# A change to a kernel

A Trainium2 kernel in Tile for eight cores. Each change is traced through the code before it is run; then its result is given, and at the end why.

## The inputs

From the reference program:

~~~python
kernel_name = 'mk_seq_preln_d1_jaxref_r4_123956'
~~~

The reference program's inputs, by name, type and shape, before any split over the cores:

~~~text
L0_attn_hidden_states: bfloat16 [2, 2048, 256]
L0_attn_Wq: bfloat16 [256, 256]
L0_attn_bq: bfloat16 [256]
L0_attn_Wqa: bfloat16 [256, 16]
L0_attn_bqa: bfloat16 [16]
L0_attn_Wk: bfloat16 [256, 256]
L0_attn_bk: bfloat16 [256]
L0_attn_Wka: bfloat16 [256, 16]
L0_attn_bka: bfloat16 [16]
L0_attn_Wt: bfloat16 [256, 256]
L0_attn_bt: bfloat16 [256]
L0_ffn_norm_weight: bfloat16 [256]
L0_ffn_router_w: bfloat16 [8, 256]
L0_ffn_sw1: bfloat16 [256, 1024]
L0_ffn_sb1: bfloat16 [1024]
L0_ffn_sw2: bfloat16 [1024, 256]
L0_ffn_sb2: bfloat16 [256]
L0_ffn_ew1: bfloat16 [8, 256, 1024]
L0_ffn_eb1: bfloat16 [8, 1024]
L0_ffn_ew2: bfloat16 [8, 1024, 256]
L0_ffn_eb2: bfloat16 [8, 256]
~~~

## The kernel

This version passes the check below.

~~~python
from contextlib import ExitStack
from concourse import mybir
from concourse.replica_groups import get_cc_xor_peer_info
import concourse.bass as bass
bf = mybir.dt.bfloat16
f32 = mybir.dt.float32
i16 = mybir.dt.int16
i32 = mybir.dt.int32
u32 = mybir.dt.uint32
ALU = mybir.AluOpType
ACT = mybir.ActivationFunctionType
AX = mybir.AxisListType
ENG = mybir.EngineType
def input_shard_spec():
    return {"L0_attn_hidden_states": ("core_a", ("core_b", "hbm"), None)}
def kernel(tc, ins, outs):
    nc = tc.nc
    out = outs[0]
    G = [list(range(8))]
    V, S, P, T = nc.vector, nc.scalar, nc.gpsimd, nc.tensor
    pid = V.partition_id()
    b4 = V.snap((pid // 4) * 4, min_val=0, max_val=4)
    x_in = ins["L0_attn_hidden_states"]
    def after(late, early):
        tc.add_manual_dep(late.ins, early.ins.name,
                          mybir.DependencyInfo(mybir.DependencyClass.Sync, mybir.DependencyReason.DATA), reason="pace")
    with ExitStack() as es:
        cp = es.enter_context(tc.sbuf_pool(name="const", bufs=1))
        wp = es.enter_context(tc.sbuf_pool(name="wts", bufs=1))
        sp = es.enter_context(tc.sbuf_pool(name="work", bufs=1))
        rp = es.enter_context(tc.sbuf_pool(name="rot", bufs=2))
        r4 = es.enter_context(tc.sbuf_pool(name="rot4", bufs=3))
        pacc = es.enter_context(tc.psum_pool(name="pacc", bufs=1))
        pmm = es.enter_context(tc.psum_pool(name="pmm", bufs=4))
        psm = es.enter_context(tc.psum_pool(name="psm", bufs=2))
        es.enter_context(tc.manual_schedule(engines={ENG.PE, ENG.SP, ENG.DVE, ENG.Activation, ENG.Pool}))
        def mm(shape, dt=f32):
            return pmm.tile(shape, dt, name="mm", tag="mm")
        def sm(shape, dt=f32):
            return psm.tile(shape, dt, name="sm", tag="sm")
        def wt(name, shape):
            return wp.tile(shape, bf, name=name)
        bj = cp.tile([128, 9], f32, name="bj")
        V.memset(bj[:], 0.0)
        V.tensor_copy(bj[:, 8:9], bj[:, bass.ds(b4, 1)])
        kd = "(k p) n -> p k n"
        xb = sp.tile([128, 4, 256], bf, name="xb")
        xsrc = x_in[0].rearrange("(p a) d -> p a d", a=4)
        Wq, Wk, Wt_ = wt("Wq", [128, 2, 256]), wt("Wk", [128, 2, 256]), wt("Wt", [128, 2, 256])
        Wqa, Wka = wt("Wqa", [128, 2, 16]), wt("Wka", [128, 2, 16])
        nc.sync.dma_start(out=xb[:, 0:2], in_=xsrc[:, 0:2])
        nc.scalar.dma_start(out=Wq[:], in_=ins["L0_attn_Wq"][:, :].rearrange(kd, p=128))
        nc.sync.dma_start(out=xb[:, 2:4], in_=xsrc[:, 2:4])
        nc.scalar.dma_start(out=Wqa[:], in_=ins["L0_attn_Wqa"][:, :].rearrange(kd, p=128))
        nc.sync.dma_start(out=Wk[:], in_=ins["L0_attn_Wk"][:, :].rearrange(kd, p=128))
        vecs = wt("vecs", [128, 4, 2])
        nc.sync.dma_start(out=Wka[:], in_=ins["L0_attn_Wka"][:, :].rearrange(kd, p=128))
        for i, n in enumerate(("L0_attn_bq", "L0_attn_bk", "L0_ffn_norm_weight", "L0_attn_bt")):
            nc.sync.dma_start(out=vecs[:, i], in_=ins[n][:].rearrange("(k p) -> p k", p=128))
        nc.sync.dma_start(out=Wt_[:], in_=ins["L0_attn_Wt"][:, :].rearrange(kd, p=128))
        rw, rows = wt("rw", [8, 256]), wt("rows", [1, 3, 256])
        nc.sync.dma_start(out=rw[:], in_=ins["L0_ffn_router_w"][:, :])
        for i, n in enumerate(("L0_attn_bq", "L0_attn_bt", "L0_ffn_sb2")):
            nc.sync.dma_start(out=rows[:, i], in_=ins[n][:].unsqueeze(0))
        sb1, eb1, eb2 = wt("sb1", [128, 8]), wt("eb1", [128, 8, 8]), wt("eb2", [8, 256])
        sw1, sw2 = wt("sw1", [128, 2, 1024]), wt("sw2", [128, 8, 256])
        w2r = "(p m) n -> p m n"
        ew1 = [wt(f"ew1_{e}", [128, 2, 1024]) for e in range(8)]
        ew2 = [wt(f"ew2_{e}", [128, 8, 256]) for e in range(8)]
        def load_big(t, src, gate):
            after(nc.sync.dma_start(out=t[:], in_=src), gate)
        def load_expert(e, which, gate):
            if which == 1:
                load_big(ew1[e], ins["L0_ffn_ew1"][e].rearrange(kd, p=128), gate)
            else:
                load_big(ew2[e], ins["L0_ffn_ew2"][e].rearrange(w2r, m=8), gate)
        onesb = cp.tile([128, 128], bf, name="onesb")
        P.memset(onesb[:], 1.0)
        identb = cp.tile([128, 128], bf, name="identb")
        P.affine_select(out=identb[:], in_=onesb[:], compare_op=ALU.is_equal, fill=0.0, base=0,
                        pattern=[[-1, 128]], channel_multiplier=1)
        cneg = cp.tile([128, 256], bf, name="cneg")
        P.memset(cneg[:], -1.0 / 256.0)
        Cm = cp.tile([128, 2, 256], bf, name="Cm")
        P.affine_select(out=Cm[:], in_=cneg[:].unsqueeze(1).to_broadcast([128, 2, 256]), compare_op=ALU.not_equal,
                        fill=255.0 / 256.0, base=0, pattern=[[128, 2], [-1, 256]], channel_multiplier=1)
        expo = cp.tile([128, 4], f32, name="expo")
        P.memset(expo[:], -0.5)
        onesf = cp.tile([128, 128], f32, name="onesf")
        P.memset(onesf[:], 1.0)
        warm = cp.tile([128, 1], f32, name="warm")
        S.activation(warm[:], onesb[:, 0:1], ACT.Exp)
        st = sp.tile([128, 4, 6], f32, name="st")
        mv = sp.tile([128, 4, 2], f32, name="mv")
        rs1 = sp.tile([128, 4], f32, name="rs1")
        xT = sp.tile([128, 2, 512], bf, name="xT")
        def tr_w(W):
            pt = mm([128, 2, 256], bf)
            for ki in range(2):
                for ko in range(2):
                    T.transpose(pt[:, ko, ki * 128:(ki + 1) * 128], W[:, ki, ko * 128:(ko + 1) * 128], identb[:])
            return pt
        def center(W, transposed):
            pt = mm([128, 2, 256])
            for j in range(2):
                for k in range(2):
                    if transposed:
                        T.matmul(pt[:, j], lhsT=W[:, k, j * 128:(j + 1) * 128], rhs=Cm[:, k], start=(k == 0), stop=(k == 1))
                    else:
                        T.matmul(pt[:, j], lhsT=Cm[:, k, j * 128:(j + 1) * 128], rhs=W[:, k], start=(k == 0), stop=(k == 1))
            return pt
        def wtile(name):
            return wp.tile([128, 2, 256], bf, name=name)
        def proj(Wc, a, pt):
            for k in range(2):
                T.matmul(pt[:], lhsT=xT[:, k, a * 128:(a + 1) * 128], rhs=Wc[:, k], start=(k == 0), stop=(k == 1))
        def stats(a):
            V.bn_stats(out=st[:, a], in_=xb[:, a])
            V.bn_aggr(out=mv[:, a], in_=st[:, a])
        def xT_half(h):
            pt = mm([128, 2, 256], bf)
            for a in range(2):
                for k in range(2):
                    T.transpose(pt[:, k, a * 128:(a + 1) * 128], xb[:, 2 * h + a, k * 128:(k + 1) * 128], identb[:])
            return pt
        def warm_pe(n):
            pt = mm([128, 128])
            for _ in range(n):
                T.matmul(pt[:], lhsT=onesb[:], rhs=onesb[:], start=True, stop=True)
        warm_pe(17)
        p0 = xT_half(0)
        S.copy(xT[:, :, 0:256], p0[:])
        pWqT = center(Wq, True)
        WqTc = wtile("WqTc")
        S.copy(WqTc[:], pWqT[:])
        p1 = xT_half(1)
        ve1 = sp.tile([128, 4], f32, name="ve1")
        def bn(a):
            V.bn_stats(out=st[:, a], in_=xb[:, a])
        def ag(a):
            V.bn_aggr(out=mv[:, a], in_=st[:, a])
        bn(0)
        bn(1)
        ag(0)
        bn(2)
        ag(1)
        bn(3)
        ag(2)
        ag(3)
        V.tensor_scalar(out=ve1[:], in0=mv[:, :, 1], scalar1=1e-5, scalar2=None, op0=ALU.add)
        P.tensor_tensor(out=rs1[:], in0=ve1[:], in1=expo[:], op=ALU.pow)
        V.tensor_copy(xT[:, :, 256:512], p1[:])
        hm0 = cp.tile([128, 2, 16], f32, name="hm0")
        hm = cp.tile([128, 2, 16], f32, name="hm")
        P.affine_select(out=hm0[:], in_=onesf[:, :32].rearrange("p (k h) -> p k h", k=2), compare_op=ALU.is_ge, fill=0.0, base=0,
                        pattern=[[128, 2], [-16, 16]], channel_multiplier=1)
        P.affine_select(out=hm[:], in_=hm0[:], compare_op=ALU.is_ge, fill=0.0, base=15,
                        pattern=[[-128, 2], [16, 16]], channel_multiplier=-1)
        warm_pe(3)
        pf = sm([128, 2, 16])
        for ki in range(2):
            for ko in range(2):
                T.matmul(pf[:, ki], lhsT=WqTc[:, ko, ki * 128:(ki + 1) * 128], rhs=Wqa[:, ko], start=(ko == 0), stop=(ko == 1))
        Wqq = sp.tile([128, 2, 16], bf, name="Wqq")
        V.tensor_scalar(out=Wqq[:], in0=pf[:], scalar1=0.25, scalar2=None, op0=ALU.mult)
        pWqc = center(Wq, False)
        Wqc = wtile("Wqc")
        S.copy(Wqc[:], pWqc[:])
        triu = cp.tile([128, 128], bf, name="triu")
        P.affine_select(out=triu[:], in_=onesb[:], compare_op=ALU.is_gt, fill=0.0, base=0,
                        pattern=[[1, 128]], channel_multiplier=-1)
        iot = cp.tile([128, 1024], i16, name="iot")
        P.iota(iot[:], pattern=[[1, 1024]], base=0, channel_multiplier=0)
        io8 = cp.tile([128, 8, 8], f32, name="io8")
        P.iota(io8[:], pattern=[[0, 8], [1, 8]], base=0, channel_multiplier=0, allow_small_or_imprecise_dtypes=True)
        def score_mm(LT, W):
            ps = sm([128, 4, 16])
            for a in range(4):
                for k in range(2):
                    T.matmul(ps[:, a], lhsT=LT[:, k, a * 128:(a + 1) * 128], rhs=W[:, k], start=(k == 0), stop=(k == 1))
            return ps
        def b4h(ap):
            return ap.unsqueeze(1).to_broadcast([128, 4, 16])
        def soft_max(ps, tag, fill1, fill2, fill3):
            sc = sp.tile([128, 4, 16], f32, name="sc" + tag)
            V.tensor_tensor(out=sc[:], in0=ps[:], in1=rs1[:].unsqueeze(2).to_broadcast([128, 4, 16]), op=ALU.mult)
            m16 = sp.tile([128, 16], bf, name="m16" + tag)
            V.tensor_reduce(out=m16[:], in_=sc[:].rearrange("p a h -> p h a"), axis=AX.X, op=ALU.max)
            pT = sm([16, 128], bf)
            T.transpose(pT[:], m16[:], identb[:])
            fill1()
            nm = sp.tile([16, 1], f32, name="nm" + tag)
            V.tensor_reduce(out=nm[:], in_=pT[:], axis=AX.X, op=ALU.max, negate=True)
            mb = sp.tile([16, 128], bf, name="mb" + tag)
            V.tensor_scalar(out=mb[:], in0=onesb[:16, :], scalar1=nm[:], scalar2=None, op0=ALU.mult)
            pa = sm([128, 2, 3, 16])
            T.matmul(pa[:, :, 2], lhsT=mb[:], rhs=identb[:16, :16].unsqueeze(1).to_broadcast([16, 2, 16]), start=True, stop=True)
            fill2()
            d = sp.tile([128, 4, 16], f32, name="d" + tag)
            V.tensor_tensor(out=d[:], in0=sc[:], in1=b4h(pa[:, 0, 2]), op=ALU.add)
            E = sp.tile([128, 4, 16], bf, name="E" + tag)
            S.activation(E[:], d[:], ACT.Exp)
            fill3()
            return E, pa
        def pool_send(E, pa, tok, tag):
            for j in range(2):
                for a in range(4):
                    T.matmul(pa[:, j, 0], lhsT=tok[:, a, j * 128:(j + 1) * 128], rhs=E[:, a], start=(a == 0), stop=(a == 3))
            for a in range(4):
                T.matmul(pa[:, :, 1], lhsT=onesb[:], rhs=E[:, a].unsqueeze(1).to_broadcast([128, 2, 16]), start=(a == 0), stop=(a == 3))
            t = sp.tile([128, 2, 3, 16], f32, name="t" + tag)
            V.tensor_tensor(out=t[:], in0=pa[:], in1=hm[:].unsqueeze(2).to_broadcast([128, 2, 3, 16]), op=ALU.mult)
            pay = sp.tile([128, 6], f32, name="pay" + tag)
            V.tensor_reduce(out=pay[:], in_=t[:].rearrange("p k j h -> p (k j) h"), axis=AX.X, op=ALU.add)
            al = sp.tile([128, 8, 6], f32, name="al" + tag)
            with tc.collective(replica_groups=G, shared_outs=[al[:]], sems=1) as cc:
                (recv,) = cc.sems
                inc = cc.remote_dma_broadcast_einops(al[:], pay[:], remote_sem=recv, repeat="R p f -> S p R f")
                cc.wait_inc(recv, inc, acquire=[al[:]])
            return al
        def combine(al, tag):
            my = al[:, bass.ds(b4, 4), :].rearrange("p r (k j) -> p r k j", k=2)
            M = sp.tile([128, 2], f32, name="M" + tag)
            first = V.tensor_reduce(out=M[:], in_=my[:, :, :, 2].rearrange("p r k -> p k r"), axis=AX.X, op=ALU.min)
            F = sp.tile([128, 4, 2], f32, name="F" + tag)
            V.tensor_tensor(out=F[:], in0=M[:].unsqueeze(1).to_broadcast([128, 4, 2]), in1=my[:, :, :, 2], op=ALU.subtract)
            F2 = sp.tile([128, 4, 2], f32, name="F2" + tag)
            S.activation(F2[:], F[:], ACT.Exp)
            W = sp.tile([128, 4, 2, 2], f32, name="W" + tag)
            V.tensor_tensor(out=W[:], in0=my[:, :, :, 0:2], in1=F2[:].unsqueeze(3).to_broadcast([128, 4, 2, 2]), op=ALU.mult)
            R = sp.tile([128, 2, 2], f32, name="R" + tag)
            V.tensor_reduce(out=R[:], in_=W[:].rearrange("p r k j -> p k j r"), axis=AX.X, op=ALU.add)
            pr = sp.tile([128, 2], f32, name="pr" + tag)
            ri = sp.tile([128, 2], f32, name="ri" + tag)
            V.reciprocal(ri[:], R[:, :, 1])
            V.tensor_tensor(out=pr[:], in0=R[:, :, 0], in1=ri[:], op=ALU.mult)
            return pr, first
        Qt = sp.tile([128, 4, 256], bf, name="Qt")
        Kt = sp.tile([128, 4, 256], bf, name="Kt")
        Wkc = wtile("Wkc")
        def evac_tok(eng, dst, a, pt):
            if eng is S:
                S.activation(dst[:, a], pt[:], ACT.Copy, scale=rs1[:, a:a + 1])
            else:
                V.tensor_scalar(out=dst[:, a], in0=pt[:], scalar1=rs1[:, a:a + 1], scalar2=None, op0=ALU.mult)
        ps = score_mm(xT, Wqq)
        def tok_tile(Wc, dst, a, eng):
            pt = mm([128, 256])
            proj(Wc, a, pt)
            return lambda: evac_tok(eng, dst, a, pt)
        def fills(Wc, dst):
            late = []
            def f1():
                tok_tile(Wc, dst, 0, S)()
            def f2():
                late.append(tok_tile(Wc, dst, 1, S))
                late.append(tok_tile(Wc, dst, 2, V))
                late.append(tok_tile(Wc, dst, 3, S))
            def f3():
                for f in late:
                    f()
            return f1, f2, f3
        Eq, paq = soft_max(ps, "q", *fills(Wqc, Qt))
        alq = pool_send(Eq, paq, Qt, "q")
        pWkc = center(Wk, False)
        S.copy(Wkc[:], pWkc[:])
        vecf = cp.tile([128, 4, 2], f32, name="vecf")
        V.tensor_copy(vecf[:], vecs[:])
        Wka25 = sp.tile([128, 2, 16], f32, name="Wka25")
        V.tensor_scalar(out=Wka25[:], in0=Wka[:], scalar1=0.25, scalar2=None, op0=ALU.mult)
        Wkab = sp.tile([128, 2, 16], f32, name="Wkab")
        V.tensor_tensor(out=Wkab[:], in0=Wka25[:], in1=vecf[:, 0].unsqueeze(2).to_broadcast([128, 2, 16]), op=ALU.mult)
        kT = sp.tile([128, 2, 512], bf, name="kT")
        for j in range(2):
            pt = mm([128, 512])
            for k in range(2):
                T.matmul(pt[:], lhsT=Wkc[:, k, j * 128:(j + 1) * 128], rhs=xT[:, k], start=(k == 0), stop=(k == 1))
            (S.copy if j == 0 else V.tensor_copy)(kT[:, j], pt[:])
        pr1, g1 = combine(alq, "q")
        after(nc.sync.dma_start(out=sb1[:], in_=ins["L0_ffn_sb1"][:].rearrange("(p m) -> p m", m=8)), g1)
        after(nc.sync.dma_start(out=eb2[:], in_=ins["L0_ffn_eb2"][:, :]), g1)
        load_big(sw1, ins["L0_ffn_sw1"][:, :].rearrange(kd, p=128), g1)
        load_big(sw2, ins["L0_ffn_sw2"][:, :].rearrange(w2r, m=8), g1)
        Wa = sp.tile([128, 2, 16], bf, name="Wa")
        for k in range(2):
            V.scalar_tensor_tensor(out=Wa[:, k], in0=Wka25[:, k], scalar=pr1[:, k:k + 1], in1=Wkab[:, k], op0=ALU.mult, op1=ALU.add)
        qT = sp.tile([128, 2, 512], bf, name="qT")
        for k in range(2):
            pt = mm([128, 512], bf)
            for a in range(4):
                T.transpose(pt[:, a * 128:(a + 1) * 128], Qt[:, a, k * 128:(k + 1) * 128], identb[:])
            S.activation(qT[:, k], pt[:], ACT.Identity, bias=vecf[:, 0, k:k + 1])
        warm_pe(8)
        ps = score_mm(kT, Wa)
        pq = sp.tile([128, 2], f32, name="pq")
        V.tensor_tensor(out=pq[:], in0=pr1[:], in1=vecf[:, 0], op=ALU.add)
        x1p = [pacc.tile([128, 2, 256], f32, name=f"x1p{h}") for h in range(2)]
        def x1(a):
            return x1p[a // 2][:, a % 2]
        def acc_mm(a, lhsT, rhs, start=False, stop=False):
            T.matmul(x1(a), lhsT=lhsT, rhs=rhs, start=start, stop=stop, skip_group_check=True)
        Ek, pak = soft_max(ps, "k", *fills(Wkc, Kt))
        alk = pool_send(Ek, pak, Kt, "k")
        sb1f = cp.tile([128, 8], f32, name="sb1f")
        P.tensor_copy(sb1f[:], sb1[:])
        eoS = []
        for i in range(2):
            t = sp.tile([128, 2, 512], bf, name=f"eoS{i}")
            P.memset(t[:], 0.0)
            eoS.append(t)
        ev = sp.tile([128, 4, 7, 256], bf, name="ev")
        P.memset(ev[:], 0.0)
        WqT, WtT = wtile("WqT"), wtile("WtT")
        p = tr_w(Wt_)
        S.copy(WtT[:], p[:])
        prw = sm([128, 2, 8], bf)
        for k in range(2):
            T.transpose(prw[:, k], rw[:, k * 128:(k + 1) * 128], identb[:8, :8])
        Rf = sp.tile([128, 2, 8], f32, name="Rf")
        V.tensor_tensor(out=Rf[:], in0=prw[:], in1=vecf[:, 2].unsqueeze(2).to_broadcast([128, 2, 8]), op=ALU.mult)
        def split(dst, src):
            V.tensor_copy(dst[:, :, 0:8], src)
            V.tensor_tensor(out=dst[:, :, 8:16], in0=src, in1=dst[:, :, 0:8], op=ALU.subtract)
        RH = sp.tile([128, 2, 16], bf, name="RH")
        split(RH, Rf[:])
        for a in range(4):
            acc_mm(a, identb[:], xb[:, a], start=(a % 2 == 0))
            acc_mm(a, identb[:], Qt[:, a])
            for i in range(2):
                acc_mm(a, onesb[0:1, :], rows[:, i])
        p = tr_w(Wq)
        def hl_mm(dst, l0, l1, W):
            for i, (k, o) in enumerate(((0, 0), (1, 0), (0, 8), (1, 8))):
                T.matmul(dst, lhsT=(l0, l1)[k], rhs=W[:, k, o:o + 8], start=(i == 0), stop=(i == 3))
        pwr = sm([128, 2, 8])
        for j in range(2):
            hl_mm(pwr[:, j], WtT[:, 0, j * 128:(j + 1) * 128], WtT[:, 1, j * 128:(j + 1) * 128], RH)
        warm_pe(8)
        def s48(name):
            return sp.tile([128, 4, 8], f32, name=name)
        def s4(name):
            return sp.tile([128, 4], f32, name=name)
        def bc(ap):
            return ap.unsqueeze(2).to_broadcast([128, 4, 8])
        def be(ap):
            return ap.unsqueeze(1).to_broadcast([128, 4, 8])
        pr2, g2 = combine(alk, "k")
        S.copy(WqT[:], p[:])
        load_expert(0, 1, g2)
        after(nc.sync.dma_start(out=eb1[:], in_=ins["L0_ffn_eb1"][:, :].rearrange("e (p m) -> p e m", m=8)), g2)
        load_expert(0, 2, g2)
        for e in range(1, 8):
            load_expert(e, 1, g2)
            load_expert(e, 2, g2)
        pk = sp.tile([128, 2], f32, name="pk")
        for k in range(2):
            V.tensor_scalar(out=pk[:, k:k + 1], in0=pr2[:, k:k + 1], scalar1=vecf[:, 1, k:k + 1], scalar2=pq[:, k:k + 1],
                            op0=ALU.add, op1=ALU.mult)
        Wts = sp.tile([128, 2, 256], bf, name="Wts")
        for k in range(2):
            V.tensor_scalar(out=Wts[:, k], in0=Wt_[:, k], scalar1=pk[:, k:k + 1], scalar2=None, op0=ALU.mult)
        WtR = sp.tile([128, 2, 8], f32, name="WtR")
        V.tensor_copy(WtR[:], pwr[:])
        bqb = sp.tile([128, 2, 128], bf, name="bqb")
        btb = sp.tile([128, 2, 128], bf, name="btb")
        for k in range(2):
            V.tensor_scalar(out=bqb[:, k], in0=onesb[:], scalar1=vecf[:, 0, k:k + 1], scalar2=None, op0=ALU.mult)
            V.tensor_scalar(out=btb[:, k], in0=onesb[:], scalar1=vecf[:, 3, k:k + 1], scalar2=None, op0=ALU.mult)
        RHm = sp.tile([128, 2, 8], f32, name="RHm")
        for k in range(2):
            V.scalar_tensor_tensor(out=RHm[:, k], in0=WtR[:, k], scalar=pk[:, k:k + 1], in1=Rf[:, k], op0=ALU.mult, op1=ALU.add)
        RM = sp.tile([128, 2, 16], bf, name="RM")
        def x1_tile(a):
            for k in range(2):
                acc_mm(a, qT[:, k, a * 128:(a + 1) * 128], Wts[:, k], stop=(k == 1))
        for a in range(4):
            x1_tile(a)
        st2 = sp.tile([128, 4, 6], f32, name="st2")
        mv2 = sp.tile([128, 4, 2], f32, name="mv2")
        fr, nb2, ve2 = s4("fr"), s4("nb2"), s4("ve2")
        hh = sp.tile([128, 4, 256], bf, name="hh")
        nT = sp.tile([128, 2, 512], bf, name="nT")
        def bn2(a):
            V.bn_stats(out=st2[:, a], in_=x1(a))
        def ag2(a):
            V.bn_aggr(out=mv2[:, a], in_=st2[:, a])
        def pow2(h):
            hs = slice(2 * h, 2 * h + 2)
            V.tensor_scalar(out=ve2[:, hs], in0=mv2[:, hs, 1], scalar1=1.0 + 1e-8, scalar2=1e-13, op0=ALU.mult, op1=ALU.add)
            P.tensor_tensor(out=fr[:, hs], in0=ve2[:, hs], in1=expo[:, hs], op=ALU.pow)
        def ln2_apply(h):
            hs = slice(2 * h, 2 * h + 2)
            V.scalar_tensor_tensor(out=nb2[:, hs], in0=mv2[:, hs, 0], scalar=-1.0, in1=fr[:, hs], op0=ALU.mult, op1=ALU.mult)
            a = 2 * h
            V.tensor_scalar(out=hh[:, a], in0=x1(a), scalar1=mv2[:, a, 0:1], scalar2=fr[:, a:a + 1],
                            op0=ALU.subtract, op1=ALU.mult)
            a = 2 * h + 1
            S.activation(hh[:, a], x1(a), ACT.Identity, scale=fr[:, a:a + 1], bias=nb2[:, a:a + 1])
            pt = mm([128, 2, 256], bf)
            for a in range(2):
                for k in range(2):
                    T.transpose(pt[:, k, a * 128:(a + 1) * 128], hh[:, 2 * h + a, k * 128:(k + 1) * 128], identb[:])
            return pt
        def ln2_evac(h, pt):
            V.tensor_scalar(out=nT[:, 0, h * 256:(h + 1) * 256], in0=pt[:, 0], scalar1=vecf[:, 2, 0:1], scalar2=None, op0=ALU.mult)
            S.activation(nT[:, 1, h * 256:(h + 1) * 256], pt[:, 1], ACT.Copy, scale=vecf[:, 2, 1:2])
        bn2(0)
        bn2(1)
        ag2(0)
        ag2(1)
        split(RM, RHm[:])
        pow2(0)
        bn2(2)
        bn2(3)
        ag2(2)
        ag2(3)
        pow2(1)
        pb = sm([128, 6, 8])
        for a in range(4):
            sl = slice(a * 128, (a + 1) * 128)
            hl_mm(pb[:, a], xT[:, 0, sl], xT[:, 1, sl], RH)
        hl_mm(pb[:, 4], onesb[:], onesb[:], RH)
        hl_mm(pb[:, 5], btb[:, 0], btb[:, 1], RH)
        pg_ = sm([128, 3, 8])
        for j in range(2):
            hl_mm(pg_[:, j], WqT[:, 0, j * 128:(j + 1) * 128], WqT[:, 1, j * 128:(j + 1) * 128], RM)
        hl_mm(pg_[:, 2], bqb[:, 0], bqb[:, 1], RM)
        GM = sp.tile([128, 2, 16], bf, name="GM")
        csb = sp.tile([128, 2, 8], f32, name="csb")
        base = s48("base")
        pt0 = ln2_apply(0)
        split(GM, pg_[:, 0:2])
        V.tensor_copy(csb[:], pb[:, 4:6])
        V.tensor_tensor(out=base[:], in0=pb[:, 0:4], in1=be(csb[:, 1]), op=ALU.add)
        V.tensor_tensor(out=base[:], in0=base[:], in1=be(pg_[:, 2]), op=ALU.add)
        pt1 = ln2_apply(1)
        ln2_evac(0, pt0)
        pl = sm([128, 5, 8])
        hl_mm(pl[:, 4], onesb[:], onesb[:], GM)
        for a in range(4):
            sl = slice(a * 128, (a + 1) * 128)
            hl_mm(pl[:, a], xT[:, 0, sl], xT[:, 1, sl], GM)
        ln2_evac(1, pt1)
        lg, lgm, lm2, cg = s48("lg"), s48("lgm"), s48("lm2"), sp.tile([128, 8], f32, name="cg")
        V.tensor_copy(cg[:], pl[:, 4])
        V.tensor_tensor(out=lm2[:], in0=be(csb[:, 0]), in1=bc(mv2[:, :, 0]), op=ALU.mult)
        V.tensor_tensor(out=lgm[:], in0=be(cg[:]), in1=bc(mv[:, :, 0]), op=ALU.mult)
        V.tensor_tensor(out=lm2[:], in0=base[:], in1=lm2[:], op=ALU.subtract)
        V.tensor_tensor(out=lg[:], in0=pl[:, 0:4], in1=lgm[:], op=ALU.subtract)
        V.tensor_tensor(out=lg[:], in0=lg[:], in1=bc(rs1[:]), op=ALU.mult)
        V.tensor_tensor(out=lg[:], in0=lg[:], in1=lm2[:], op=ALU.add)
        V.tensor_tensor(out=lg[:], in0=lg[:], in1=bc(fr[:]), op=ALU.mult)
        gsh = rp.tile([128, 8, 512], bf, name="gsh", tag="g")
        def shared1(m, eng):
            ph = mm([128, 512])
            for k in range(2):
                T.matmul(ph[:], lhsT=sw1[:, k, m::8], rhs=nT[:, k], start=(k == 0), stop=(k == 1))
            if eng is S:
                S.activation(gsh[:, m], ph[:], ACT.Relu, bias=sb1f[:, m:m + 1])
            else:
                V.tensor_scalar(out=gsh[:, m], in0=ph[:], scalar1=sb1f[:, m:m + 1], scalar2=0.0, op0=ALU.add, op1=ALU.max)
        def shared2(a):
            for m in range(8):
                acc_mm(a, gsh[:, m, a * 128:(a + 1) * 128], sw2[:, m])
            acc_mm(a, onesb[0:1, :], rows[:, 2])
        for m in range(3):
            shared1(m, S)
        ex, pr = s48("ex"), s48("pr")
        S.activation(ex[:], lg[:], ACT.Exp, scale=-1.0)
        V.tensor_scalar(out=ex[:], in0=ex[:], scalar1=1.0, scalar2=None, op0=ALU.add)
        V.reciprocal(pr[:], ex[:])
        mx8 = s48("mx8")
        ix8 = sp.tile([128, 4, 8], u32, name="ix8")
        for a in range(4):
            V.max(out=mx8[:, a], in_=pr[:, a])
        for a in range(4):
            V.max_index(out=ix8[:, a], in_max=mx8[:, a], in_values=pr[:, a])
        ixf = sp.tile([128, 4, 2], f32, name="ixf")
        V.tensor_copy(ixf[:], ix8[:, :, 0:2])
        oh = sp.tile([128, 4, 2, 8], f32, name="oh")
        V.tensor_tensor(out=oh[:], in0=io8[:].rearrange("p (a t) e -> p a t e", a=4),
                        in1=ixf[:].unsqueeze(3).to_broadcast([128, 4, 2, 8]), op=ALU.is_equal)
        mask = sp.tile([128, 4, 8], bf, name="mask")
        V.tensor_tensor(out=mask[:], in0=oh[:, :, 0], in1=oh[:, :, 1], op=ALU.add)
        for m in range(3, 8):
            shared1(m, S)
        pe2 = sm([128, 2, 8], bf)
        for k in range(2):
            T.transpose(pe2[:, k], eb2[:, k * 128:(k + 1) * 128], identb[:8, :8])
        eb2T = sp.tile([128, 2, 8], f32, name="eb2T")
        prk = sm([128, 5, 8])
        for a in range(4):
            T.matmul(prk[:, 4], lhsT=onesb[:], rhs=mask[:, a], start=(a == 0), stop=(a == 3))
        for a in range(4):
            for j in range(a + 1):
                T.matmul(prk[:, a], lhsT=(triu[:] if j == a else onesb[:]), rhs=mask[:, j], start=(j == 0), stop=(j == a))
        mb_, rk = s48("mb_"), s48("rk")
        V.tensor_scalar(out=mb_[:], in0=mask[:], scalar1=1024.0, scalar2=-1024.0, op0=ALU.mult, op1=ALU.add)
        ci = sp.tile([1, 8], i32, name="ci")
        V.tensor_scalar(out=ci[:], in0=prk[0:1, 4], scalar1=1.0, scalar2=512.0, op0=ALU.max, op1=ALU.min)
        V.tensor_tensor(out=rk[:], in0=prk[:, 0:4], in1=mb_[:], op=ALU.add)
        cnt = sp.tile([128, 8], f32, name="cnt")
        V.tensor_copy(cnt[:], prk[:, 4])
        rank = s48("rank")
        V.tensor_copy(rank[:], prk[:, 0:4])
        V.tensor_copy(eb2T[:], pe2[:])
        eb1f = cp.tile([128, 8, 8], f32, name="eb1f")
        P.tensor_copy(eb1f[:], eb1[:])
        shared2(0)
        inc_ = sp.tile([128, 8], f32, name="inc_")
        V.tensor_tensor_scan(out=inc_[:], data0=onesf[:, :8], data1=cnt[:], initial=0.0, op0=ALU.mult, op1=ALU.add)
        off = sp.tile([128, 8], f32, name="off")
        V.tensor_tensor(out=off[:], in0=inc_[:], in1=cnt[:], op=ALU.subtract)
        oi = sp.tile([1, 8], i32, name="oi")
        V.tensor_copy(oi[:], off[0:1, :])
        why = "counts are clamped to 1..512 and offsets are prefix sums of the 1024 picks"
        _, n_e = nc.values_load_multi_w_load_instructions(ci[0:1, :], engines=[ENG.PE, ENG.Activation, ENG.DVE], min_val=0, max_val=512,
                                                          skip_runtime_bounds_check_because=why)
        sh = {}
        for nm, eng in (("T", T), ("S", S), ("V", V)):
            sh[nm] = [eng.shape_register(e) for e in range(8)]
            for q in range(2):
                eng.move_shape(sh[nm][4 * q:4 * q + 4], [[(1, n_e[e])] for e in range(4 * q, 4 * q + 4)])
        def dyn(nm, e, ap):
            return ap.shape_from_register(sh[nm][e])
        xga = {}
        Pes = {}
        def build(e):
            Pe = rp.tile([128, 4, 512], bf, name="Pe")
            for a in range(4):
                V.tensor_scalar(out=dyn("V", e, Pe[:, a]), in0=dyn("V", e, iot[:, 0:512]), scalar1=rk[:, a, e:e + 1], scalar2=None, op0=ALU.is_equal)
            Pes[e] = Pe
        def gather(e):
            xga[e] = r4.tile([128, 2, 512], bf, name="xga")
            for k in range(2):
                pg = mm([128, 512])
                for a in range(4):
                    T.matmul(dyn("T", e, pg[:]), lhsT=hh[:, a, k * 128:(k + 1) * 128], rhs=dyn("T", e, Pes[e][:, a]), start=(a == 0), stop=(a == 3))
                S.activation(dyn("S", e, xga[e][:, k]), dyn("S", e, pg[:]), ACT.Copy, scale=vecf[:, 2, k:k + 1])
        build(0)
        shared2(1)
        gather(0)
        build(1)
        shared2(2)
        gather(1)
        shared2(3)
        _, o_e = nc.values_load_multi_w_load_instructions(oi[0:1, :], engines=[ENG.DVE], min_val=0, max_val=1024,
                                                          skip_runtime_bounds_check_because=why)
        V.tensor_tensor(out=rank[:], in0=rank[:], in1=be(off[:]), op=ALU.add)
        pos, wgt = [], []
        den = s4("den")
        V.tensor_tensor(out=den[:], in0=mx8[:, :, 0], in1=mx8[:, :, 1], op=ALU.add)
        V.tensor_scalar(out=den[:], in0=den[:], scalar1=1e-6, scalar2=None, op0=ALU.add)
        V.reciprocal(den[:], den[:])
        for i in range(2):
            t = s48(f"gp{i}")
            V.tensor_tensor(out=t[:], in0=rank[:], in1=oh[:, :, i], op=ALU.mult)
            p_ = s4(f"pos{i}")
            V.tensor_reduce(out=p_[:], in_=t[:], axis=AX.X, op=ALU.add)
            w_ = s4(f"w{i}")
            V.tensor_tensor(out=w_[:], in0=mx8[:, :, i], in1=den[:], op=ALU.mult)
            pos.append(p_)
            wgt.append(w_)
        Pw = sp.tile([128, 4, 1024], bf, name="Pw")
        Sm = sp.tile([128, 8, 512], bf, name="Sm")
        def onehots(a):
            t1 = r4.tile([128, 1024], bf, name="t1")
            t2 = r4.tile([128, 1024], bf, name="t2")
            V.tensor_scalar(out=t1[:], in0=iot[:], scalar1=pos[0][:, a:a + 1], scalar2=wgt[0][:, a:a + 1], op0=ALU.is_equal, op1=ALU.mult)
            V.tensor_scalar(out=t2[:], in0=iot[:], scalar1=pos[1][:, a:a + 1], scalar2=wgt[1][:, a:a + 1], op0=ALU.is_equal, op1=ALU.mult)
            P.tensor_tensor(out=Pw[:, a], in0=t1[:], in1=t2[:], op=ALU.add)
        def sm_block(j, copy):
            pt = mm([128, 512], bf)
            for a in range(4):
                T.transpose(pt[:, a * 128:(a + 1) * 128], Pw[:, a, j * 128:(j + 1) * 128], identb[:])
            copy(Sm[:, j], pt[:])
        eoT = sp.tile([128, 2, 1536], bf, name="eoT")
        gs = {}
        def stage1(e):
            g = rp.tile([128, 8, 512], bf, name="g")
            for m in range(8):
                ph = mm([128, 512])
                for k in range(2):
                    T.matmul(dyn("T", e, ph[:]), lhsT=ew1[e][:, k, m::8], rhs=dyn("T", e, xga[e][:, k]), start=(k == 0), stop=(k == 1))
                if m % 2 == 0:
                    S.activation(dyn("S", e, g[:, m]), dyn("S", e, ph[:]), ACT.Relu, bias=eb1f[:, e, m:m + 1])
                else:
                    V.tensor_scalar(out=dyn("V", e, g[:, m]), in0=dyn("V", e, ph[:]), scalar1=eb1f[:, e, m:m + 1], scalar2=0.0, op0=ALU.add, op1=ALU.max)
            gs[e] = g
        def stage2(e):
            for k in range(2):
                po = sm([128, 512])
                for m in range(8):
                    T.matmul(dyn("T", e, po[:]), lhsT=ew2[e][:, m, k * 128:(k + 1) * 128], rhs=dyn("T", e, gs[e][:, m]), start=(m == 0), stop=(m == 7))
                S.activation(dyn("S", e, eoS[e % 2][:, k]), dyn("S", e, po[:]), ACT.Identity, bias=eb2T[:, k, e:e + 1])
            V.tensor_copy(eoT[:, :, bass.ds(o_e[e], 512)], eoS[e % 2][:])
        build(2)
        for a in range(4):
            onehots(a)
        for e in range(8):
            stage1(e)
            if e + 2 < 8:
                gather(e + 2)
            if e + 3 < 8:
                build(e + 3)
            if e:
                stage2(e - 1)
            for j in {4: (0, 1), 5: (2, 3), 6: (4, 5), 7: (6, 7)}.get(e, ()):
                sm_block(j, V.tensor_copy if j % 2 else S.copy)
        stage2(7)
        eo = sp.tile([128, 8, 256], bf, name="eo", tag="f4")
        for j in range(8):
            pt = mm([128, 256], bf)
            for k in range(2):
                T.transpose(pt[:, k * 128:(k + 1) * 128], eoT[:, k, j * 128:(j + 1) * 128], identb[:])
            (V.tensor_copy if j % 2 else S.copy)(eo[:, j], pt[:])
        of = out[:].flatten_outer_dims().rearrange("(r p a) d -> p r a d", r=8, p=128)
        order = (0, 2, 1, 3)
        obs = {}
        for a in order:
            for j in range(8):
                acc_mm(a, Sm[:, j, a * 128:(a + 1) * 128], eo[:, j], stop=(j == 7))
            ob = sp.tile([128, 256], bf, name=f"ob{a}")
            (V.tensor_copy if a % 2 else S.copy)(ob[:], x1(a))
            obs[a] = ob
        with tc.collective(replica_groups=G, shared_outs=[ev[:]], sems=4) as cc:
            for arm in tc.SwitchCoreId([ENG.Pool]):
                r = arm.logical % 8
                node, first = arm.node_id_4, arm.logical % 128 - r
                if r == 0:
                    cc.wait_entry_barrier(synchronizes=[ev[:]])
                    n = sum(get_cc_xor_peer_info(first + q, q, node_id_4=node).peer_dma_mask.bit_count() for q in range(1, 8))
                    for a in order:
                        cc.wait_inc(cc.sems[a], n, acquire=[ev[:, a]])
                else:
                    to = get_cc_xor_peer_info(first + r, r, node_id_4=node)
                    for a in order:
                        cc.remote_dma(ev[:, a, r - 1], obs[a][:], remote_sem=cc.sems[a], pid=to.peer_pid,
                                      routing_id=to.peer_routing_id, dma_engine_mask=to.peer_dma_mask)
        for a in order:
            nc.sync.dma_start(out=of[:, 0, a], in_=obs[a][:])
            nc.sync.dma_start(out=of[:, 1:8, a], in_=ev[:, a])
~~~

## The check

Each version is built for the chip and then run in the instruction-level simulator with its race detector on. The run must end, and the outputs must be finite and agree with the reference within bounds. A version can fail by a data race, a semaphore race, a deadlock, NaN or inf, wrong values, a read of memory that it has not written, or a refusal by the build. The simulator fills memory that was never written with NaN and refuses most reads of bytes that still belong to an earlier tile. Tile gives a tile its slot at its first write; tiles of one tag take their slots in the order in which the code first writes them, while other ready work may be reordered; a deadlock over slots is found when the kernel is built. The race detector takes semaphore waits and drains, with what follows from them, as order. Queue order serves between TensorE's matmuls and transposes, except in the row-tile case below; on another engine it does not order a compute instruction's write after an earlier compute instruction's read, whatever the distance. It also counts as data races, when nothing orders them, two engines on one PSUM bank and 32-partition quadrant, reads included; two matmuls from different row tiles of one tiling mode into one bank and quadrant; and two Pool instructions in which different Q7 cores both read or both write the same 16 partitions, the cores being counted from each operand's start partition. A wait on an engine's compute instruction covers its earlier compute instructions. Most reads of SBUF or PSUM bytes last written under another tensor's name are refused, padding included.

## Change 1, to the kernel above

~~~diff
--- before.py
+++ after.py
@@ -58,10 +58,11 @@
         for i, n in enumerate(("L0_attn_bq", "L0_attn_bk", "L0_ffn_norm_weight", "L0_attn_bt")):
             nc.sync.dma_start(out=vecs[:, i], in_=ins[n][:].rearrange("(k p) -> p k", p=128))
         nc.sync.dma_start(out=Wt_[:], in_=ins["L0_attn_Wt"][:, :].rearrange(kd, p=128))
-        rw, rows = wt("rw", [8, 256]), wt("rows", [1, 3, 256])
+        rw, rows, sb2r = wt("rw", [8, 256]), wt("rows", [2, 256]), wt("sb2r", [1, 256])
         nc.sync.dma_start(out=rw[:], in_=ins["L0_ffn_router_w"][:, :])
-        for i, n in enumerate(("L0_attn_bq", "L0_attn_bt", "L0_ffn_sb2")):
-            nc.sync.dma_start(out=rows[:, i], in_=ins[n][:].unsqueeze(0))
+        for i, n in enumerate(("L0_attn_bq", "L0_attn_bt")):
+            nc.sync.dma_start(out=rows[i:i + 1, :], in_=ins[n][:].unsqueeze(0))
+        nc.sync.dma_start(out=sb2r[:], in_=ins["L0_ffn_sb2"][:].unsqueeze(0))
         sb1, eb1, eb2 = wt("sb1", [128, 8]), wt("eb1", [128, 8, 8]), wt("eb2", [8, 256])
         sw1, sw2 = wt("sw1", [128, 2, 1024]), wt("sw2", [128, 8, 256])
         w2r = "(p m) n -> p m n"
@@ -218,7 +219,7 @@
                 inc = cc.remote_dma_broadcast_einops(al[:], pay[:], remote_sem=recv, repeat="R p f -> S p R f")
                 cc.wait_inc(recv, inc, acquire=[al[:]])
             return al
-        def combine(al, tag):
+        def combine(al, tag, scale=None):
             my = al[:, bass.ds(b4, 4), :].rearrange("p r (k j) -> p r k j", k=2)
             M = sp.tile([128, 2], f32, name="M" + tag)
             first = V.tensor_reduce(out=M[:], in_=my[:, :, :, 2].rearrange("p r k -> p k r"), axis=AX.X, op=ALU.min)
@@ -233,7 +234,13 @@
             pr = sp.tile([128, 2], f32, name="pr" + tag)
             ri = sp.tile([128, 2], f32, name="ri" + tag)
             V.reciprocal(ri[:], R[:, :, 1])
-            V.tensor_tensor(out=pr[:], in0=R[:, :, 0], in1=ri[:], op=ALU.mult)
+            num = R[:, :, 0]
+            if scale is not None:
+                u = sp.tile([128, 2], f32, name="u" + tag)
+                V.tensor_tensor(out=u[:], in0=num, in1=scale[:], op=ALU.mult)
+                num = u[:]
+            pr = sp.tile([128, 2], f32, name="pr" + tag)
+            V.tensor_tensor(out=pr[:], in0=num, in1=ri[:], op=ALU.mult)
             return pr, first
         Qt = sp.tile([128, 4, 256], bf, name="Qt")
         Kt = sp.tile([128, 4, 256], bf, name="Kt")
@@ -244,26 +251,24 @@
             else:
                 V.tensor_scalar(out=dst[:, a], in0=pt[:], scalar1=rs1[:, a:a + 1], scalar2=None, op0=ALU.mult)
         ps = score_mm(xT, Wqq)
+        pWkc = center(Wk, False)
+        S.copy(Wkc[:], pWkc[:])
         def tok_tile(Wc, dst, a, eng):
             pt = mm([128, 256])
             proj(Wc, a, pt)
             return lambda: evac_tok(eng, dst, a, pt)
-        def fills(Wc, dst):
-            late = []
-            def f1():
-                tok_tile(Wc, dst, 0, S)()
-            def f2():
-                late.append(tok_tile(Wc, dst, 1, S))
-                late.append(tok_tile(Wc, dst, 2, V))
-                late.append(tok_tile(Wc, dst, 3, S))
-            def f3():
-                for f in late:
-                    f()
-            return f1, f2, f3
-        Eq, paq = soft_max(ps, "q", *fills(Wqc, Qt))
+        late = []
+        def fq1():
+            tok_tile(Wqc, Qt, 0, S)()
+        def fq2():
+            late.append(tok_tile(Wqc, Qt, 1, S))
+            late.append(tok_tile(Wqc, Qt, 2, V))
+            late.append(tok_tile(Wqc, Qt, 3, S))
+        def fq3():
+            for f in late:
+                f()
+        Eq, paq = soft_max(ps, "q", fq1, fq2, fq3)
         alq = pool_send(Eq, paq, Qt, "q")
-        pWkc = center(Wk, False)
-        S.copy(Wkc[:], pWkc[:])
         vecf = cp.tile([128, 4, 2], f32, name="vecf")
         V.tensor_copy(vecf[:], vecs[:])
         Wka25 = sp.tile([128, 2, 16], f32, name="Wka25")
@@ -275,7 +280,7 @@
             pt = mm([128, 512])
             for k in range(2):
                 T.matmul(pt[:], lhsT=Wkc[:, k, j * 128:(j + 1) * 128], rhs=xT[:, k], start=(k == 0), stop=(k == 1))
-            (S.copy if j == 0 else V.tensor_copy)(kT[:, j], pt[:])
+            S.copy(kT[:, j], pt[:])
         pr1, g1 = combine(alq, "q")
         after(nc.sync.dma_start(out=sb1[:], in_=ins["L0_ffn_sb1"][:].rearrange("(p m) -> p m", m=8)), g1)
         after(nc.sync.dma_start(out=eb2[:], in_=ins["L0_ffn_eb2"][:, :]), g1)
@@ -284,22 +289,35 @@
         Wa = sp.tile([128, 2, 16], bf, name="Wa")
         for k in range(2):
             V.scalar_tensor_tensor(out=Wa[:, k], in0=Wka25[:, k], scalar=pr1[:, k:k + 1], in1=Wkab[:, k], op0=ALU.mult, op1=ALU.add)
+        for a in range(4):
+            tok_tile(Wkc, Kt, a, S)()
         qT = sp.tile([128, 2, 512], bf, name="qT")
-        for k in range(2):
+        def q_transposed(k):
             pt = mm([128, 512], bf)
             for a in range(4):
                 T.transpose(pt[:, a * 128:(a + 1) * 128], Qt[:, a, k * 128:(k + 1) * 128], identb[:])
             S.activation(qT[:, k], pt[:], ACT.Identity, bias=vecf[:, 0, k:k + 1])
-        warm_pe(8)
+        q_transposed(0)
         ps = score_mm(kT, Wa)
         pq = sp.tile([128, 2], f32, name="pq")
         V.tensor_tensor(out=pq[:], in0=pr1[:], in1=vecf[:, 0], op=ALU.add)
+        bkq = sp.tile([128, 2], f32, name="bkq")
         x1p = [pacc.tile([128, 2, 256], f32, name=f"x1p{h}") for h in range(2)]
         def x1(a):
             return x1p[a // 2][:, a % 2]
         def acc_mm(a, lhsT, rhs, start=False, stop=False):
             T.matmul(x1(a), lhsT=lhsT, rhs=rhs, start=start, stop=stop, skip_group_check=True)
-        Ek, pak = soft_max(ps, "k", *fills(Wkc, Kt))
+        q_transposed(1)
+        def fk1():
+            for a in (0, 1):
+                acc_mm(a, identb[:], xb[:, a], start=(a % 2 == 0))
+        def fk2():
+            for a in (2, 3):
+                acc_mm(a, identb[:], xb[:, a], start=(a % 2 == 0))
+            acc_mm(0, identb[:], Qt[:, 0])
+        def fk3():
+            V.tensor_tensor(out=bkq[:], in0=pq[:], in1=vecf[:, 1], op=ALU.mult)
+        Ek, pak = soft_max(ps, "k", fk1, fk2, fk3)
         alk = pool_send(Ek, pak, Kt, "k")
         sb1f = cp.tile([128, 8], f32, name="sb1f")
         P.tensor_copy(sb1f[:], sb1[:])
@@ -324,10 +342,9 @@
         RH = sp.tile([128, 2, 16], bf, name="RH")
         split(RH, Rf[:])
         for a in range(4):
-            acc_mm(a, identb[:], xb[:, a], start=(a % 2 == 0))
-            acc_mm(a, identb[:], Qt[:, a])
-            for i in range(2):
-                acc_mm(a, onesb[0:1, :], rows[:, i])
+            if a:
+                acc_mm(a, identb[:], Qt[:, a])
+            acc_mm(a, onesb[0:2, :], rows[:])
         p = tr_w(Wq)
         def hl_mm(dst, l0, l1, W):
             for i, (k, o) in enumerate(((0, 0), (1, 0), (0, 8), (1, 8))):
@@ -344,7 +361,7 @@
             return ap.unsqueeze(2).to_broadcast([128, 4, 8])
         def be(ap):
             return ap.unsqueeze(1).to_broadcast([128, 4, 8])
-        pr2, g2 = combine(alk, "k")
+        pr2, g2 = combine(alk, "k", pq)
         S.copy(WqT[:], p[:])
         load_expert(0, 1, g2)
         after(nc.sync.dma_start(out=eb1[:], in_=ins["L0_ffn_eb1"][:, :].rearrange("e (p m) -> p e m", m=8)), g2)
@@ -353,9 +370,7 @@
             load_expert(e, 1, g2)
             load_expert(e, 2, g2)
         pk = sp.tile([128, 2], f32, name="pk")
-        for k in range(2):
-            V.tensor_scalar(out=pk[:, k:k + 1], in0=pr2[:, k:k + 1], scalar1=vecf[:, 1, k:k + 1], scalar2=pq[:, k:k + 1],
-                            op0=ALU.add, op1=ALU.mult)
+        V.tensor_tensor(out=pk[:], in0=pr2[:], in1=bkq[:], op=ALU.add)
         Wts = sp.tile([128, 2, 256], bf, name="Wts")
         for k in range(2):
             V.tensor_scalar(out=Wts[:, k], in0=Wt_[:, k], scalar1=pk[:, k:k + 1], scalar2=None, op0=ALU.mult)
@@ -408,12 +423,12 @@
         bn2(1)
         ag2(0)
         ag2(1)
-        split(RM, RHm[:])
+        bn2(2)
         pow2(0)
-        bn2(2)
         bn2(3)
         ag2(2)
         ag2(3)
+        split(RM, RHm[:])
         pow2(1)
         pb = sm([128, 6, 8])
         for a in range(4):
@@ -430,11 +445,11 @@
         base = s48("base")
         pt0 = ln2_apply(0)
         split(GM, pg_[:, 0:2])
+        pt1 = ln2_apply(1)
+        ln2_evac(0, pt0)
         V.tensor_copy(csb[:], pb[:, 4:6])
         V.tensor_tensor(out=base[:], in0=pb[:, 0:4], in1=be(csb[:, 1]), op=ALU.add)
         V.tensor_tensor(out=base[:], in0=base[:], in1=be(pg_[:, 2]), op=ALU.add)
-        pt1 = ln2_apply(1)
-        ln2_evac(0, pt0)
         pl = sm([128, 5, 8])
         hl_mm(pl[:, 4], onesb[:], onesb[:], GM)
         for a in range(4):
@@ -462,9 +477,8 @@
         def shared2(a):
             for m in range(8):
                 acc_mm(a, gsh[:, m, a * 128:(a + 1) * 128], sw2[:, m])
-            acc_mm(a, onesb[0:1, :], rows[:, 2])
-        for m in range(3):
-            shared1(m, S)
+            acc_mm(a, onesb[0:1, :], sb2r[:])
+        shared1(0, S)
         ex, pr = s48("ex"), s48("pr")
         S.activation(ex[:], lg[:], ACT.Exp, scale=-1.0)
         V.tensor_scalar(out=ex[:], in0=ex[:], scalar1=1.0, scalar2=None, op0=ALU.add)
@@ -482,7 +496,7 @@
                         in1=ixf[:].unsqueeze(3).to_broadcast([128, 4, 2, 8]), op=ALU.is_equal)
         mask = sp.tile([128, 4, 8], bf, name="mask")
         V.tensor_tensor(out=mask[:], in0=oh[:, :, 0], in1=oh[:, :, 1], op=ALU.add)
-        for m in range(3, 8):
+        for m in range(1, 8):
             shared1(m, S)
         pe2 = sm([128, 2, 8], bf)
         for k in range(2):
@@ -543,7 +557,6 @@
         build(1)
         shared2(2)
         gather(1)
-        shared2(3)
         _, o_e = nc.values_load_multi_w_load_instructions(oi[0:1, :], engines=[ENG.DVE], min_val=0, max_val=1024,
                                                           skip_runtime_bounds_check_because=why)
         V.tensor_tensor(out=rank[:], in0=rank[:], in1=be(off[:]), op=ALU.add)
@@ -593,21 +606,30 @@
                 for m in range(8):
                     T.matmul(dyn("T", e, po[:]), lhsT=ew2[e][:, m, k * 128:(k + 1) * 128], rhs=dyn("T", e, gs[e][:, m]), start=(m == 0), stop=(m == 7))
                 S.activation(dyn("S", e, eoS[e % 2][:, k]), dyn("S", e, po[:]), ACT.Identity, bias=eb2T[:, k, e:e + 1])
+        def pack(e):
             V.tensor_copy(eoT[:, :, bass.ds(o_e[e], 512)], eoS[e % 2][:])
         build(2)
-        for a in range(4):
-            onehots(a)
+        onehots(0)
+        onehots(1)
+        onehots(2)
         for e in range(8):
             stage1(e)
+            if e == 0:
+                onehots(3)
+            if e >= 2:
+                pack(e - 2)
             if e + 2 < 8:
                 gather(e + 2)
             if e + 3 < 8:
                 build(e + 3)
             if e:
                 stage2(e - 1)
-            for j in {4: (0, 1), 5: (2, 3), 6: (4, 5), 7: (6, 7)}.get(e, ()):
-                sm_block(j, V.tensor_copy if j % 2 else S.copy)
+            for j in {3: (0, 1), 4: (2, 3), 5: (4, 5), 6: (6, 7)}.get(e, ()):
+                sm_block(j, V.tensor_copy)
         stage2(7)
+        pack(6)
+        pack(7)
+        shared2(3)
         eo = sp.tile([128, 8, 256], bf, name="eo", tag="f4")
         for j in range(8):
             pt = mm([128, 256], bf)
~~~

### Trace

1. The diff, hunk by hunk.
- Loads: `rows` becomes [2,256], `sb2r` [1,256] is new, and three DMAs fill them.
- `combine`: optional `scale`, new tile `u`, and a second `pr` tile of the same name.
- Query phase: `pWkc` and `Wkc` move ahead of the softmax; the fills become `fq1..3`; both `kT` halves go to ScalarE.
- Key phase: Kt tiles (tag `mm`) are made after `Wa`; `q_transposed` replaces the loop; `warm_pe(8)` goes; `fk1..3` start `x1p` and write `bkq`.
- The accumulation loop skips Qt for a=0 and uses `rows[:]` with two ones rows. `pk` becomes `pr2 + bkq`.
- LN2: `split(RM)` and the `csb`/`base` lines move.
- `shared2` uses `sb2r`; one `shared1` instead of three precedes the exp.
- `shared2(3)` moves from before the expert loop to after `pack(7)`.
- `stage2` loses its copy to `pack`; `onehots(3)` and the `sm_block` calls move.

2. Bias rows: `rows[i:i + 1, :]` for i=0,1 fills partitions 0 and 1 by separate DMAs. `acc_mm(a, onesb[0:2, :], rows[:])` has K=2, both operands starting at partition 0, so it adds bq+bt to each output row. `sb2r` is loaded under its own name and read at K=1. This closes.

3. Does the doubled `pr` tile take a slot twice? The first object of `pr = sp.tile(...)` is rebound before any write. A slot is given at the first write, so only the second object takes one. How a never-written tile is treated beyond that is not printed; no fault is claimed.

4. Algebra: the old value is `(pr2 + bk) * pq`. The new one is `(num * pq) * ri + pq * bk`, the same product expanded. `pq` is written right after `score_mm(kT, Wa)`, before `combine(alk, "k", pq)`. `bkq` is written in `fk3`, before `pk`. All are VectorE operands of shape [128,2] in SBUF. Closed.

5. `Wkc`: `pWkc = center(Wk, False)` and `S.copy(Wkc[:], pWkc[:])` now precede `fq1`. The readers, `kT` and the Kt tiles, come later. In `fq2` three `mm` tiles are open, within four buffers, and `fq3` evacuates them. Kt: four times projection then `evac_tok(S, ...)`, each freeing its slot in turn. ScalarE stands behind F2, which waits for VectorE on the collective, and nothing there waits for Kt. `pool_send(Ek, pak, Kt, "k")` reads Kt afterwards. Closed.

6. x1p bits: `fk1` runs a=0 with start and a=1 without; `fk2` runs a=2 with start and a=3 without, then Qt into a=0. The Trainium skill's PSUM page says that the first flag clears the whole bank's bits, so a=1 and a=3 overwrite clear columns and every later matmul adds. The loop adds Qt for a=1..3 only, so each is added once. TensorE order holds. Closed.

7. LN2: `RM` is written before `pg_` reads it in the code. `pl` (tag `sm`, two buffers: pb, pg_, pl) needs pb's slot, which the `csb` copy and the first `base` add release. Before these VectorE runs `ln2_apply(1)` and `ln2_evac(0, pt0)`, which need TensorE transposes that stand ahead of `pl`. No cycle. `shared1(0)` against three only moves work past the exp; all m=0..7 still run once, and `gsh` is complete before `shared2(0)`.

8. `pack`: trip e=2 does stage1(2), `pack(0)` reading eoS[0], then `stage2(1)` writing eoS[1]. Trip 3 does `pack(1)`, then `stage2(2)` rewriting eoS[0] after pack(0). At the end come stage2(7) into eoS[1], `pack(6)` and `pack(7)`; pack(5), at e=7, precedes stage2(7). Offsets ascend, so each copy's tail is overwritten by the next, as wanted. `eoT` keeps 1024+512 columns. Closed.

9. One-hots: `onehots(3)` is issued at e=0 and `sm_block(0)` at e=3, so all four Pw rows are written before it. t1 and t2 have three buffers each; the fourth waits for the Pool add of a=0, which waits for nothing later. Closed.

10. `shared2(3)`: what does it hold? It reads `gsh[:, m, 384:512]` for m=0..7. The tile is `gsh = rp.tile([128, 8, 512], bf, name="gsh", tag="g")`, and `rp` has `bufs=2`. The expert tiles are `g = rp.tile([128, 8, 512], bf, name="g")`, whose default tag comes from that name, "g". The explicit `tag="g"` on gsh joins it to them, with equal shape. So on two slots gsh takes slot 0 and g(0) slot 1, and g(1) needs either of them released.

11. Before the change the last reader of gsh was `shared2(3)` ahead of the loop, so slot 0 was free when stage1(1) wrote g(1). Now the last reader follows `stage2(7)`. Trip e=0: g(0) takes slot 1, with no stage2. Trip e=1: the first write of g(1) is the ScalarE `S.activation(dyn("S", e, g[:, m]), ...)` for m=0. It needs a slot. Slot 1 holds g(0), read by stage2(0), which comes after stage1(1) in the code. Slot 0 holds gsh, read by shared2(3).

12. Can either slot be released first? Within stage1(1), TensorE fills `mm` tiles m=0..3 and then waits for a slot, since m=0..3 are evacuated only by the blocked ScalarE and VectorE writes into g(1). TensorE then reaches neither `stage2(0)` nor `shared2(3)`. ScalarE waits on the slot and TensorE waits on ScalarE: a cycle.

13. Could shared2(3) be hoisted, its inputs being ready early? `tc.manual_schedule(engines={ENG.PE, ..., ENG.Activation, ...})` names TensorE, so code order is kept on it. Nothing else frees gsh: its reads by `shared2(0..2)` are early, but the tile is released only after all its accessors. The suspicion does not close.

14. Ranking: no race or value fault was found in the other places. The cycle through tag "g" does not depend on timing, and such slot deadlocks are found at build, ahead of any simulated value. The forecast is a deadlock: g(1) in stage1(1) needs the slot of `gsh`, while `shared2(3)` now stands behind `stage2(7)` on TensorE. The remaining doubt is whether the default tag of `name="g"` is indeed "g", which the explicit tag strongly suggests.

Verdict before the run: it deadlocks (chance of passing: 4 in 100).

### Result

The version deadlocked.

~~~text
concourse.bass_interp.DeadlockException: Deadlock detected!
Tile g_1001 (needed by I-1005, InstActivation from kernel.py::599) is waiting for a slot of tag 'g' (without tag= or offset=, a tile's tag is its name) of pool 'rot' (bufs=2); all of that tag's slots are held by g_945, gsh_696.
Tile mm_1018 (needed by I-1019, InstMatmult from kernel.py::597) is waiting for a slot of tag 'mm' (without tag= or offset=, a tile's tag is its name) of pool 'pmm' (bufs=4); all of that tag's slots are held by mm_1002, mm_1006, mm_1010, mm_1014.
If the tiles on a line above must be live at the same time, raise bufs= for their tag or give some of them another tag.
Core 0, ins I-1013, InstActivation from kernel.py::599 deadlocked waiting for instruction I-1005, InstActivation from kernel.py::599 to start in instruction I-1013
Core 0, ins I-1017, InstTensorScalarPtr from kernel.py::601 deadlocked waiting for instruction I-1009, InstTensorScalarPtr from kernel.py::601 to start in instruction I-1017
Core 0, ins I-1020, InstMatmult from kernel.py::597 deadlocked waiting for instruction I-1019, InstMatmult from kernel.py::597 to start in instruction I-1020
Core 0, ins I-1021, InstActivation from kernel.py::599 deadlocked waiting for instruction I-1020, InstMatmult from kernel.py::597 to complete in instruction I-1021
Core 0, ins I-1021, InstActivation from kernel.py::599 deadlocked waiting for instruction I-1013, InstActivation from kernel.py::599 to start in instruction I-1021
Core 0, ins I-1023, InstMatmult from kernel.py::597 deadlocked waiting for instruction I-1019, InstMatmult from kernel.py::597 to start in instruction I-1023
Core 0, ins I-1025, InstTensorScalarPtr from kernel.py::601 deadlocked waiting for instruction
~~~

## Trying a fix

Steps 10 to 12 found this fault: the message's g_1001 is g(1), g_945 is g(0), and gsh_696 is the tile that the moved `shared2(3)` keeps live. I-1005 is the ScalarE write of step 11, and mm_1018 the TensorE wait of step 12.

~~~diff
--- before.py
+++ after.py
@@ -466,5 +466,5 @@
         V.tensor_tensor(out=lg[:], in0=lg[:], in1=lm2[:], op=ALU.add)
         V.tensor_tensor(out=lg[:], in0=lg[:], in1=bc(fr[:]), op=ALU.mult)
-        gsh = rp.tile([128, 8, 512], bf, name="gsh", tag="g")
+        gsh = sp.tile([128, 8, 512], bf, name="gsh", tag="f4")
         def shared1(m, eng):
             ph = mm([128, 512])
~~~

Tag "g" keeps two slots for the expert tiles alone. `gsh` shares the single slot "f4" of `sp` with `eo`, first written after `shared2(3)`, so no cycle forms. The slot grows from 4096 to 8192 bytes per partition, for a total near 210240 of about 212992. A separate slot beside `eo` would exceed that. Space is the main risk; the late one-hot and pack orders look sound. Chance of passing: 88 in 100.

The patched version passed the check.

The run confirms that `gsh` on tag "f4" fits and that the loop no longer stalls; the patched version was not run on a chip. The patch cures the fault for the check and keeps the late `shared2(3)`. `eo` follows `shared2(3)` on TensorE anyway, so no overlap is given up, only 4096 bytes per partition. The total near 210240 and the forecast's "would exceed that" are estimates that no run tested.

## Why change 1 failed

A tile's slot comes free only after all its accessors, and a tile without tag= or offset= takes its name as its tag, so `gsh` and the expert tiles `g` draw on the same two slots. A later first write on the tag must find a slot whose release does not stand behind that write. In the first kernel `shared2(3)` stood before the expert loop, so `gsh` was released before the second expert tile was needed.

On a chip. The build stops while the instructions are being ordered, so no program exists and nothing reaches a chip.

The trace in hindsight. The forecast was right, and for the real cause: step 12 decided it, and steps 10 and 11 hold. The doubt left in step 14, whether the default tag of `name="g"` is "g", is settled by the message.

Step 3 left the handling of the never-written first `pr` tile open. The patched version keeps that line and passes, so it does no harm here. Step 13 rests on reading `manual_schedule` as code order, which both results fit.

The pass also agrees with the closed steps on values and races, steps 4, 6 and 8 among them, though no run tested those hunks alone.

To carry over. When a change moves a tile's last reader later, list every tile that shares its tag, by default names too, and check that the next first write on that tag still finds a slot released by work that does not stand behind that write.
